# A change to a kernel

A Trainium2 kernel in raw Bass. Each change is traced through the code before it is run; then its result is given, and at the end why.

## The kernel

This version passes the check below. Parts that the changes do not touch are left out, as marked.

~~~python
from contextlib import ExitStack, contextmanager
import numpy as np
import concourse.bass as bass
from concourse import mybir
from concourse.alu_op_type import AluOpType as ALU
F32 = mybir.dt.float32
F32R = mybir.dt.float32r
BF16 = mybir.dt.bfloat16
I32 = mybir.dt.int32
U32 = mybir.dt.uint32
ACT = mybir.ActivationFunctionType
AX_X = mybir.AxisListType.X
P = 128
B, L, D = 8, 256, 1024
TILES = B * L // P
KD = D // P
# ... lines 17 to 36 left out
def at_least(eng, sem, n):
    if not isinstance(n, int) or n > 0:
        eng.wait_ge(sem, n)
# ... lines 40 to 65 left out
    for at in (p + 0.5, L - 0.5 - p):
# ... lines 67 to 78 left out
def lag_attention(nc, x, ctx, gate, tables, Wq, Wq_home, X, scales_after, produced):
    C = 512
    with ExitStack() as ctx_:
        def sb(name, shape, dt=F32):
            return ctx_.enter_context(nc.sbuf_tensor("la_" + name, shape, dt))
        held = ctx_.enter_context(phase_semaphores(nc, reuse=True))
        def sem(name):
            return held("la_" + name)
# ... lines 87 to 98 left out
        spare = sb("spare", [P, 1])
# ... lines 100 to 192 left out
        def _(pool):
# ... lines 194 to 231 left out
            def step(on, due):
                before2, before, now, after, next2 = on(-2), on(-1), on(0), on(1), on(2)
# ... lines 234 to 250 left out
        def _(act):
# ... lines 252 to 296 left out
            def step(on, due):
                now, after, next2 = on(0), on(1), on(2)
# ... lines 299 to 322 left out
        def _(dve):
# ... lines 324 to 387 left out
            def add(u, b, h, j):
# ... lines 389 to 397 left out
            def step(on, due):
                before2, before, now, after = on(-2), on(-1), on(0), on(1)
# ... lines 400 to 425 left out
        def _(pe):
# ... lines 427 to 476 left out
            def step(on, due):
                before, now, after = on(-1), on(0), on(1)
# ... lines 479 to 493 left out
EXPERTS, INTER = 16, 112
UP_COLS = 2 * INTER
MAX_TILES = 2 * B * L // P + EXPERTS
ROW_TILES = MAX_TILES + 4
class BatchScale:
    LINKS = 2
    STEPS = 8
    def __init__(self, nc, ctx, tag):
        def sb(name, shape):
            return ctx.enter_context(nc.sbuf_tensor(f"{tag}_{name}", shape, F32))
# ... lines 504 to 507 left out
        self.var, self.root, self.power, self.eps, self.step, self.spare, self.less, self.half, self.more, self.now, self.other, self.one = (small[:, i, :] for i in range(12))
        self.scale, self.shift = (sb(n, [P, TILES]) for n in ("scale", "shift"))
    def signal_with(self, sem):
        self.chain, self.var_ready, self.set, self.links, self.taken, self.ready = (
            sem(f"{self.tag}_{n}") for n in ("chain", "var_ready", "set", "links", "taken", "ready"))
# ... lines 513 to 516 left out
    def on_pool(self, pool, b, n=None):
# ... lines 518 to 535 left out
        pool.tensor_tensor(self.shift[:, bass.ds(2 * b, 2)], self.var, self.now, ALU.mult).then_inc(self.ready, 1)
        pool.wait_ge(self.ready, n + 1)
    def variance(self, dve, X, b, n=None):
# ... lines 539 to 544 left out
        last.then_inc(self.chain, 1)
        dve.wait_ge(self.chain, n + 1)
# ... lines 547 to 551 left out
EARLY = 7
# ... lines 553 to 561 left out
def route(nc, gate_wT, X, norm, normal, listed, slots, weights, first_tile, Wk, W, M32, bk, bq,
          shift, key_bias, constant):
    with ExitStack() as ctx:
        def sb(name, shape, dt=F32):
            return ctx.enter_context(nc.sbuf_tensor("rt_" + name, shape, dt))
        held = ctx.enter_context(phase_semaphores(nc))
        def sem(name):
            return held("rt_" + name)
        RING = 4
        bank = [ctx.enter_context(nc.psum_tensor(f"rt_bank{i}", [P, 512], F32)) for i in range(8)]
        xn = sb("xn", [P, RING, D])
# ... lines 573 to 576 left out
        before = sb("before", [P, P])
        ones = sb("ones", [P, P])
# ... lines 579 to 593 left out
        part = sb("part", [P, 2, TILES * 2])
# ... lines 595 to 604 left out
        s = {n: sem(n) for n in names}
        stored = [sem(f"stored{i}") for i in range(RING)]
        norm.signal_with(sem)
        block = ctx.enter_context(nc.Block())
        @block.sync
        def _(sp):
# ... lines 611 to 613 left out
            def load_part(k):
                sp.dma_start(W[1][:, k, :], Wk[k * P:(k + 1) * P, :]).then_inc(s["wk_in"], 16)
            load_part(0)
            for t in range(TILES):
                sp.wait_ge(s["xn_ready"], t + 1)
                sp.dma_start(normal[t * P:(t + 1) * P, :], xn[:, t % RING, :]).then_inc(stored[t % RING], 16)
# ... lines 620 to 624 left out
        def _(pool):
            pool.memset(ones[:], 1.0).then_inc(s["one"], 1)
            pool.wait_ge(s["one"], 1)
            pool.affine_select(out=ident[:], in_=ones[:], compare_op=ALU.is_equal, fill=0.0, base=0,
                               pattern=[[-1, P]], channel_multiplier=1).then_inc(s["consts"], 1)
            pool.affine_select(out=before[:], in_=ones[:], compare_op=ALU.is_gt, fill=0.0, base=0,
                               pattern=[[1, P]], channel_multiplier=-1).then_inc(s["consts"], 1)
            pool.iota(expert_i[:], pattern=[[1, EXPERTS]], base=0, channel_multiplier=0,
                      allow_small_or_imprecise_dtypes=True).then_inc(s["consts"], 1)
            pool.iota(token[:], pattern=[[P, TILES]], base=0, channel_multiplier=1,
                      allow_small_or_imprecise_dtypes=True).then_inc(s["consts"], 1)
            pool.iota(count_i[:], pattern=[[1, P]], base=0, channel_multiplier=0,
                      allow_small_or_imprecise_dtypes=True).then_inc(s["consts"], 1)
# ... lines 638 to 640 left out
        def _(act):
            def normalise(t):
# ... lines 643 to 647 left out
                act.activation(xn[:, t % RING, :], X[:, t, :], ACT.Identity, scale=norm.scale[:, t:t + 1],
                               bias=norm.shift[:, t:t + 1]).then_inc(s["xn_ready"], 1)
            normalise(0)
            normalise(1)
            for t in range(TILES):
# ... lines 653 to 657 left out
                act.activation(xnT[t % 2][:, 0:4, :].rearrange("p a b -> p (a b)"), bank[2 * (t % 2)][:], ACT.Copy).then_inc(s["xnT_act"], 1)
            act.wait_ge(s["gap_ready"], 1)
            act.activation(gap[:], gap[:], ACT.Exp).then_inc(s["ex_ready"], 1)
            for n in range(EARLY):
                if n == EARLY - 1:
                    act.wait_ge(s["key_sum"], 1)
                    for c in (0, 2):
                        act.activation(key_bias[:, :, c], key_sum[:], ACT.Copy).then_inc(s["key_hi"], 1)
                act.wait_ge(s["m_pe"], n + 1)
                act.activation(merged_part(M32, n), bank[n % 4][:], ACT.Copy).then_inc(s["m_out"], 1)
        @block.vector
        def _(dve):
# ... lines 670 to 674 left out
            dve.tensor_reduce(b_sum[:], bb[:], AX_X, ALU.add).then_inc(s["dot"], 1)
            def weigh(v, k):
                w, factor, total = W[v][:, k, :], b_raw[:, v, k:k + 1], by_bias[:, v, :]
# ... lines 678 to 691 left out
            def link(ins):
                nonlocal n
                n += 1
                ins.then_inc(s["chain"], 1)
                dve.wait_ge(s["chain"], n)
# ... lines 697 to 703 left out
            dve.tensor_tensor(gap[:], top[:, :, 1], top[:, :, 0], ALU.subtract).then_inc(s["gap_ready"], 1)
            link(last)
            link(dve.tensor_copy(chosen[:], top_at[:, :, 0:2]))
            dve.wait_ge(s["consts"], 3)
            experts = expert_i[:, :].unsqueeze(1).broadcast_to([P, TILES, EXPERTS])
# ... lines 709 to 712 left out
            dve.tensor_tensor(both[:], is_k[0][:], is_k[1][:], ALU.add).then_inc(s["chain"], 1)
# ... lines 714 to 742 left out
            dve.wait_ge(s["consts"], 5)
# ... lines 744 to 750 left out
            for g in range(2):
                some = slice(g * TILES, (g + 1) * TILES)
                dve.tensor_tensor(row_hot[:, some, :], count_i[:].unsqueeze(1).broadcast_to([P, TILES, P]),
                                  part[:, 0, some].unsqueeze(2).broadcast_to([P, TILES, P]), ALU.is_equal).then_inc(s["hot"], 1)
# ... lines 755 to 766 left out
        def _(pe):
            pe.wait_ge(s["consts"], 3)
# ... lines 769 to 772 left out
            def sums():
                pe.wait_ge(s["chain"], 6)
                flat = both[:].rearrange("p t e -> p (t e)")
                pe.matmul(bank[5][:, 0:TILES * EXPERTS], ones[:], flat, start=True, stop=True)
# ... lines 777 to 782 left out
            def columns():
                pe.wait_ge(s["by_bias"], 2 * KD)
                pe.wait_ge(s["dot"], 2)
                for v in range(2):
                    for i in range(KD):
                        pe.matmul(bank[7][:, v * KD + i:v * KD + i + 1], by_bias[:, v, i * P:(i + 1) * P], ones[:, 0:1], start=True, stop=True)
                pe.matmul(bank[7][:, 2 * KD:2 * KD + 1], ones[:], b_sum[:], start=True, stop=True).then_inc(s["columns"], 1)
# ... lines 790 to 809 left out
            pe.wait_ge(s["wk_in"], 16 * KD)
            for n in range(EARLY):
                if n == SUMS_AT:
                    sums()
                if n == LIST_AT:
                    lists()
                if n == EARLY - 1:
# ... lines 817 to 823 stand in the diff
            return ctx.enter_context(nc.sbuf_tensor("ex_" + name, shape, dt))
        def sem(name):
            return held("ex_" + name)
        bank = [ctx.enter_context(nc.psum_tensor(f"ex_bank{i}", [P, 512], F32)) for i in range(8)]
        SLOTS = 3
        merged_bank = [6, 7, 4, 5]
        gu = sb("gu", [P, SLOTS, KD * UP_COLS])
        dn = sb("dn", [INTER, SLOTS, D])
        small = sb("small", [P, 4], I32)
        current, nought, spare = small[:, 0:2], small[:, 2:3], small[:, 3:4]
        xr = sb("xr", [P, 2, D])
        xT = sb("xT", [P, KD, P])
        sg = sb("sg", [INTER, P])
        hT = sb("hT", [INTER, P])
# ... lines 838 to 850 stand in the diff
            def load(e):
                slot = e % SLOTS
                sp.dma_start(gu[:, slot, :], gate_up[e]).then_inc(w_in[slot], 16)
# ... lines 854 to 859 stand in the diff
                    row = sp.snap(g * P)
                    sp.wait_ge(s["y_dve"], g + 2)
                    sp.dma_start(produced[bass.ds(row, P), :], y[:]).then_inc(s["y_st"], 16)
                if e + SLOTS < EXPERTS:
                    load(e + SLOTS)
            sp.wait_ge(s["all_stored"], 1)
        @block.gpsimd
        def _(pool):
            pool.memset(ident[:], 1.0).then_inc(s["one"], 1)
            pool.wait_ge(s["one"], 1)
            pool.affine_select(out=ident[:], in_=ident[:], compare_op=ALU.is_equal, fill=0.0, base=0,
                               pattern=[[-1, P]], channel_multiplier=1).then_inc(s["consts"], 1)
            made = [0]
            def gather(g, half):
                made[0] += 2
                if isinstance(g, int):
                    reached = made[0] - 1
                else:
                    reached = 2 * g + 1
                pool.tensor_tensor(current[:, half:half + 1], listed[:, bass.ds(g, 1)], nought[:], ALU.add).then_inc(s["current"], 1)
                pool.wait_ge(s["current"], reached)
                pool.tensor_tensor(spare[:], nought[:], nought[:], ALU.add).then_inc(s["current"], 1)
                pool.indirect_dma_start(out=xr[:, half, :], out_offset=None, in_=normal,
                                        in_offset=bass.IndirectOffsetOnAxis(ap=current[:, half:half + 1], axis=0)).then_inc(arrived[half], 16)
            def landed(g, half, n):
                pool.wait_ge(arrived[half], 16 * n)
                pool.nop().then_inc(s["rows_ready"], 1)
            pool.memset(nought[:], 0).then_inc(s["one"], 1)
            pool.wait_ge(s["one"], 2)
            gather(0, 0)
            gather(1, 1)
            landed(0, 0, 1)
            total = pool.value_load(first_tile[0:1, EXPERTS:EXPERTS + 1], min_val=1, max_val=MAX_TILES)
            with pool.Fori(0, total, 2) as g:
                pool.wait_ge(s["rows_held"], g + 1)
                gather(g + 2, 0)
                landed(g + 1, 1, g // 2 + 1)
                pool.wait_ge(s["rows_held"], g + 2)
                gather(g + 3, 1)
                landed(g + 2, 0, g // 2 + 2)
            pool.wait_ge(arrived[1], ((total + 1) // 2) * 16 + 16)
            pool.nop().then_inc(s["rows_ready"], 1)
        @block.scalar
        def _(act):
# ... lines 904 to 924 stand in the diff
        def _(dve):
# ... lines 926 to 933 stand in the diff
                at_least(dve, s["turned"], 2 * g)
                dve.tensor_copy(xs, xr[:, bass.ds(g % 2, 1), :].rearrange("p o d -> p (o d)")).then_inc(s["rows_held"], 1)
            dve.wait_ge(s["m_pe"], 2 * KD - EARLY)
            hold(0)
# ... lines 938 to 952 stand in the diff
            def turn(g):
                pe.wait_ge(s["rows_held"], g + 1)
                for k in range(KD):
                    m = pe.transpose(bank[2 + k // 4][:, (k % 4) * P:(k % 4 + 1) * P], xs[:, k * P:(k + 1) * P], ident[:])
                    if k % 4 == 3:
                        m.then_inc(s["turned"], 1)
            for n in range(EARLY, 2 * KD):
                at_least(pe, s["m_out"], n - EARLY - 3)
                merged_product(pe, bank[merged_bank[n % 4]][:], W, n).then_inc(s["m_pe"], 1)
            pe.wait_ge(s["m_out"], 2 * KD - EARLY)
            turn(0)
            for e in range(EXPERTS):
# ... lines 965 to 967 left out
                with pe.Fori(lo, hi) as g:
                    pe.wait_ge(s["xT_act"], g + 1)
                    for half, done in enumerate(("gate_done", "up_done")):
                        for k in range(KD):
                            if half == 0 and k == 4:
                                pe.wait_ge(s["xT_dve"], g + 1)
                            at = k * UP_COLS + half * INTER
                            m = pe.matmul(bank[half][0:INTER, 0:P], gu[:, slot, at:at + INTER], xT[:, k, :], start=(k == 0), stop=(k == KD - 1))
                            if half == 1 and k == KD // 2 - 1:
                                m.then_inc(s["up_half"], 1)
                        m.then_inc(s[done], 1)
                    turn(g + 1)
                    pe.wait_ge(s["hT_ready"], g + 1)
                    pe.wait_ge(s["y_act"], g + 1)
                    pe.wait_ge(s["y_dve"], g + 1)
                    for i in range(2):
# ... lines 984 to 991 stand in the diff
        def pair(name, shape):
            return [sb(name + "_hi", shape, F32R), sb(name + "_lo", shape, F32R)]
        held = ctx.enter_context(phase_semaphores(nc, reuse=True))
        def sem(name):
            return held("xa_" + name)
        bank = [ctx.enter_context(nc.psum_tensor(f"xa_bank{i}", [P, 512], F32)) for i in range(8)]
        norm = BatchScale(nc, ctx, "ln")
        norm.signal_with(sem)
        after.signal_with(sem)
        got = ffn.rows
        gates = sb("gates", [P, 3])
        tg_ffn, tg, half_constant = gates[:, 0:1], gates[:, 1:2], gates[0:2, 2:3]
        row_gate = weights[:].rearrange("p t k -> p (t k)")
# ... lines 1005 to 1018 stand in the diff
        ident = sb("ident", [P, P])
        row = pair("row", [2, L])
        ones = sb("ones", [2, P], F32R)
# ... lines 1022 to 1041 stand in the diff
            sp.dma_start(tg_ffn, column(ffn_gate, 0)).then_inc(s["gate_in"], 16)
            def load_turned(b):
                at_least(sp, s["g_pe"], KD * b)
                sp.dma_start(fT[:], features_T[b:b + 1].rearrange("o (k p) t -> p (o k) t", p=P)).then_inc(s["fT_in"], 16)
# ... lines 1046 to 1052 stand in the diff
                if b + 1 < B:
                    load_turned(b + 1)
                load_rows(b)
            sp.wait_ge(s["combined"], 4 * B)
            for i in range(2):
                sp.dma_start(got[i][:], ffn.smooth_rows[i]).then_inc(ffn.rows_in[i], 16)
        @block.gpsimd
        def _(pool):
            pool.memset(nought, 0).then_inc(s["nought"], 1)
# ... lines 1062 to 1085 stand in the diff
            gather(1, 2)
            gather(1, 3)
            for b in range(B):
                if b == 1:
                    for i in range(2):
                        pool.dma_start(ffn.held[i][:].rearrange("p (k n) -> p k n", k=KD),
                                       ffn.weights[i].rearrange("(k p) n -> p k n", p=P)).then_inc(ffn.weights_in, 16)
                if b + 1 < B:
                    norm.on_pool(pool, b + 1)
                for i in range(4):
                    if b + 2 < B:
                        gather(b + 2, i)
# ... lines 1098 to 1108 stand in the diff
                act.wait_ge(s["row_pe"], b + 1)
                at_least(act, s["s_pe"], b)
                act.activation(row[0][:], row_bank, ACT.Identity, bias=half_constant).then_inc(s["row_hi"], 1)
            def g_out(b, m):
                act.wait_ge(s["g_pe"], KD * b + m + 1)
                at_least(act, s["s_pe"], b)
                act.activation(G[:, m, :], bank[2 + m % 2][:, 0:L], ACT.Identity, bias=shift[:, m:m + 1]).then_inc(s["g_out"], 1)
            def normalise(b):
# ... lines 1117 to 1119 left out
                at_least(act, s["gains"], 3 * b)
                for j in range(2):
                    tile = 2 * b + j
                    act.activation(xn[:, j, :], X[:, tile, :], ACT.Identity, scale=norm.scale[:, tile:tile + 1],
                                   bias=norm.shift[:, tile:tile + 1]).then_inc(s["xn_ready"], 1)
            def rows_out(b):
                at_least(act, s["s_pe"], b)
                for j in range(2):
# ... lines 1128 to 1142 stand in the diff
            row_high(0)
            for m in range(KD):
                if m == 6:
                    normalise(0)
                g_out(0, m)
            rows_out(0)
            features_high(1)
            for b in range(B):
                for j in range(2):
                    act.wait_ge(s["maxed"], 2 * b + j + 1)
                    act.activation(prob[:, j, :], bank[4 + j][:, 0:L], ACT.Exp, scale=SCORE_SCALE,
# ... lines 1154 to 1159 left out
                at_least(act, s["out_pe"], 4 * b)
                act.activation(pT[:].rearrange("p a b -> p (a b)"), bank[4][:], ACT.Copy).then_inc(s["pT_out"], 1)
# ... lines 1162 to 1167 left out
                if b + 2 < B:
                    features_high(b + 2)
        @block.vector
        def _(dve):
            dve.wait_ge(s["tg_done"], 2)
            dve.tensor_scalar(row_gate, row_gate, tg_ffn, None, ALU.mult).then_inc(s["row_gate"], 1)
            dve.tensor_scalar(half_constant, constant[0:2, :], 0.5, None, ALU.mult).then_inc(s["row_gate"], 1)
# ... lines 1175 to 1189 stand in the diff
                at_least(dve, s["s_pe"], b)
                dve.scalar_tensor_tensor(out=row[1][:], in0=row_bank, scalar=half_constant,
                                         in1=row[0][:].bitcast(F32), op0=ALU.add, op1=ALU.subtract).then_inc(s["row_lo"], 1)
            def rows_out(b):
                at_least(dve, s["s_pe"], b)
                for j in range(2):
# ... lines 1196 to 1211 stand in the diff
            combine(1, 1)
            rows_out(0)
            combine(1, 2)
            combine(1, 3)
            features_low(1)
            for b in range(B):
                dve.wait_ge(s["s_pe"], b + 1)
                for j in range(2):
                    last = dve.tensor_reduce(row_max[:, j:j + 1], bank[4 + j][:, 0:L], AX_X, ALU.max)
                last.then_inc(s["chain"], 1)
                dve.wait_ge(s["chain"], b + 1)
# ... lines 1223 to 1226 left out
                dve.tensor_reduce(row_sum, prob, AX_X, ALU.add).then_inc(s["gains"], 1)
                dve.wait_ge(s["gains"], 3 * b + 1)
                dve.reciprocal(row_sum, row_sum).then_inc(s["gains"], 1)
                dve.wait_ge(s["gains"], 3 * b + 2)
                dve.tensor_scalar(row_gain, row_sum, tg, None, ALU.mult).then_inc(s["gains"], 1)
                if b + 1 < B:
                    dve.wait_ge(s["combined"], 4 * (b + 2))
                    norm.variance(dve, X, b + 1)
                if b + 2 < B:
                    for i in range(4):
                        combine(b + 2, i)
                if b + 1 < B:
                    rows_out(b + 1)
                dve.wait_ge(s["gains"], 3 * b + 3)
                for i in range(4):
                    j, h = i // 2, i % 2
                    dve.wait_ge(s["out_pe"], 4 * b + i + 1)
                    x = X[:, 2 * b + j, h * 512:(h + 1) * 512]
                    dve.scalar_tensor_tensor(out=x, in0=bank[out_bank[i]][:], scalar=row_gain[:, j:j + 1], in1=x,
                                             op0=ALU.mult, op1=ALU.add).then_inc(s["added"], 1)
                if b + 2 < B:
                    features_low(b + 2)
                dve.wait_ge(s["added"], 4 * b + 4)
# ... lines 1250 to 1259 stand in the diff
                        mm = pe.transpose(bank[turned_bank[2 * j + k // 4]][:, (k % 4) * P:(k % 4 + 1) * P],
# ... lines 1261 to 1267 stand in the diff
                                       start=(k == 0 and part == 0), stop=(k == KD - 1 and part == 1))
                mm.then_inc(s["row_pe"], 1)
            def g_block(b, m):
# ... lines 1271 to 1280 stand in the diff
                mm.then_inc(s["g_pe"], 1)
            def scores(b):
                pe.wait_ge(s["xT_act"], 2 * b + 2)
# ... lines 1284 to 1289 stand in the diff
                    for m in range(KD):
                        pe.matmul(bank[4 + j][:, 0:L], xT[:, m, j * P:(j + 1) * P], G[:, m, :], start=(m == 0), stop=False)
                    for part in range(2):
                        mm = pe.matmul(bank[4 + j][:, 0:L], ones[:], row[part][:], start=False, stop=(part == 1))
                mm.then_inc(s["s_pe"], 1)
            def turn_shares(b):
                pe.wait_ge(s["exped"], 2 * b + 2)
                for j in range(2):
                    for i in range(2):
                        mm = pe.transpose(bank[4][:, i * L + j * P:i * L + (j + 1) * P], prob[:, j, i * P:(i + 1) * P], ident[:])
                mm.then_inc(s["p_turned"], 1)
            def outputs(b):
                pe.wait_ge(s["pT_out"], b + 1)
                pe.wait_ge(s["f_in"], 16 * (b + 1))
                for i in range(4):
# ... lines 1305 to 1309 left out
                    mm.then_inc(s["out_pe"], 1)
# ... lines 1311 to 1331 left out
def row(vector):
    return vector.rearrange("(a b) -> a b", a=1).partition_broadcast(P).rearrange("p a b -> p (a b)")
class Loaded:
    def __init__(self, nc, ctx, weights, smooth_rows):
        self.weights, self.smooth_rows = weights, smooth_rows
        def sb(name, shape, dt):
            return ctx.enter_context(nc.sbuf_tensor("ffn_" + name, shape, dt, side="right"))
        self.held = [sb(f"w{i}", [P, KD * HIDDEN], BF16) for i in range(2)]
        self.rows = [sb(f"row{i}", [P, D], F32) for i in range(2)]
        self.weights_in = ctx.enter_context(nc.semaphore("ffn_weights_in"))
        self.rows_in = [ctx.enter_context(nc.semaphore(f"ffn_rows_in{i}")) for i in range(2)]
def quantised_ffn(nc, ffn, w_down_T, s_gate, s_up, s_down, inv_inter, gate, X, norm, out):
    KH = HIDDEN // P
    with ExitStack() as ctx:
        def sb(name, shape, dt=F32):
            return ctx.enter_context(nc.sbuf_tensor("qf_" + name, shape, dt))
        held = ctx.enter_context(phase_semaphores(nc))
        def sem(name):
            return held("qf_" + name)
# ... lines 1351 to 1378 left out
        s = {n: sem(n) for n in names}
        vec_in = [sem(f"vec_in{i}") for i in range(6)]
# ... lines 1381 to 1393 left out
        def _(sp):
            sp.dma_start(tg[:], column(gate, 1)).then_inc(s["gate_in"], 16)
            def load_row(i, t, v):
                sp.dma_start(t[:], row(v)).then_inc(vec_in[i], 16)
# ... lines 1398 to 1402 left out
            with sp.Fori(0, TILES) as t:
                sp.wait_ge(s["added"], t + 1)
                sp.dma_start(ov[bass.ds(t, 1)].rearrange("o p d -> p (o d)"), final[:]).then_inc(s["stored"], 16)
            sp.wait_ge(s["stored"], 16 * TILES)
        @block.gpsimd
        def _(pool):
            pool.memset(minus_magic[:], -MAGIC).then_inc(s["consts"], 1)
            pool.memset(plus_magic[:], MAGIC).then_inc(s["consts"], 1)
            pool.memset(ident[:], 1.0).then_inc(s["one"], 1)
            pool.wait_ge(s["one"], 1)
            pool.affine_select(out=ident[:], in_=ident[:], compare_op=ALU.is_equal, fill=0.0, base=0,
                               pattern=[[-1, P]], channel_multiplier=1).then_inc(s["consts"], 1)
            pool.dma_start(w_d[:].rearrange("p (k n) -> p k n", k=KH), w_down_T.rearrange("(k p) n -> p k n", p=P)).then_inc(s["w_d_in"], 16)
            for i in range(2):
                pool.wait_ge(ffn.rows_in[i], 16)
            def step(on):
# ... lines 1419 to 1424 left out
                if e is not None:
                    pool.wait_ge(s["y_ready"], 2 * e + 2)
                    at_least(pool, s["stored"], 16 * e)
                    pool.tensor_tensor(final[:], y[:], tile_of(X, e), ALU.add).then_inc(s["added"], 1)
# ... lines 1429 to 1436 left out
        def _(act):
            act.wait_ge(s["gate_in"], 16)
            act.activation(tg[:], tg[:], ACT.Tanh).then_inc(s["tg_done"], 1)
            act.wait_ge(s["consts"], 3)
            def step(on):
# ... lines 1442 to 1464 left out
                if a is not None:
                    at_least(act, s["xg_ready"], a)
                    at_least(act, s["xu_ready"], a)
                    act.activation(xf[:], tile_of(X, a), ACT.Identity,
                                   scale=norm.scale[:, bass.ds(a, 1)], bias=norm.shift[:, bass.ds(a, 1)]).then_inc(s["xf_ready"], 1)
            pipeline(act, step)
        @block.vector
        def _(dve):
            def step(on):
# ... lines 1474 to 1502 left out
                if a is not None:
                    for i, ready in enumerate(("xg_ready", "xu_ready")):
                        dve.wait_ge(s[ready], a + 1)
                        dve.tensor_reduce(peak[:, i:i + 1], xs[i][:], AX_X, ALU.max, apply_absolute_value=True).then_inc(s["chain"], 1)
                    dve.wait_ge(s["chain"], 3 * a + 2)
                    dve.tensor_scalar(scale_x[:, bass.ds(a, 1), :].rearrange("p o c -> p (o c)"), peak[:], 1.0 / QMAX, 1e-8, ALU.mult, ALU.max)
                    dve.tensor_scalar(scale_now[:], peak[:], 1.0 / QMAX, 1e-8, ALU.mult, ALU.max).then_inc(s["chain"], 1)
                    dve.wait_ge(s["chain"], 3 * a + 3)
# ... lines 1511 to 1521 left out
        def _(pe):
            pe.wait_ge(s["consts"], 3)
            def step(on):
                f, m, d = on(1), on(0), on(-1)
                if isinstance(m, int) and m == 0:
                    pe.wait_ge(ffn.weights_in, 32)
# ... lines 1528 to 1549 left out
                if d is not None:
                    pe.wait_ge(s["qh_ready"], d + 1)
                    for i in range(2):
                        for k in range(KH):
                            mm = pe.matmul(bank[7 - i][:], q_h[:, k, :], w_d[:, k * D + i * 512:k * D + (i + 1) * 512],
# ... lines 1555 to 1557 left out
OUTPUT = (B, L, D)
def build(nc, x, ctx, ctx_T, g_xattn, g_ffn, router_T, gate_up, down, Wq, bq, Wk, bk, w_gate_T, w_up_T, w_down_T,
          s_gate, s_up, s_down, inv_gate, inv_up, inv_inter, tables, out):
    normal = nc.dram_tensor("normal", (TILES * P, D), F32, kind="Internal").ap()
    produced = nc.dram_tensor("produced", (MAX_TILES * P, D), F32, kind="Internal").ap()
    with ExitStack() as stack:
        def sb(name, shape, dt=F32):
            return stack.enter_context(nc.sbuf_tensor(name, shape, dt))
        shift = sb("shift", [P, KD])
        key_bias = sb("key_bias", [P, KD, 4], F32R)
        constant = sb("constant", [P, 1])
        X = sb("X", [P, TILES, D])
        running = BatchScale(nc, stack, "running_ln")
        with ExitStack() as projection:
            def with_guest(name, guest):
                at = -(-nc.sbuf_base // 32) * 32
                owner = projection.enter_context(nc.sbuf_tensor(name, [P, KD, D], F32R))
                return owner, nc.alloc_sbuf_tensor_at(guest, [P, KD, D], F32, offset=at)
            M_hi, Wq_home = with_guest("M_hi", "Wq")
            lag_attention(nc, x, ctx, g_xattn, tables, Wq, Wq_home, X, running, produced)
            M_lo, M32 = with_guest("M_lo", "M32")
            slots = projection.enter_context(nc.sbuf_tensor("slots", [P, TILES, 2], U32))
            weights = projection.enter_context(nc.sbuf_tensor("weights", [P, TILES, 2], F32))
# ... lines 1581 to 1592 stand in the diff
    from concourse.bass_utils import run_bass_kernel_spmd
    nc = bacc.Bacc("TRN2", target_bir_lowering=False, num_devices=1)
    def by_expert(w):
        return w.reshape(EXPERTS, INTER, KD, P).transpose(0, 3, 2, 1)
    def columns(v):
        return v.reshape(KD, P).T
    a = {name: np.asarray(value) for name, value in inputs.items()}
    laid_out = {
        "x": mirrored(a["x"]), "ctx": mirrored(a["ctx_4096"]), "ctx_T": mirrored(a["ctx_4096"]).transpose(0, 2, 1),
        "g_xattn": a["g_xattn"], "g_ffn": a["g_ffn"], "router_T": a["L0_ffn_gate_w"].T,
        "gate_up": np.concatenate([by_expert(a["L0_ffn_g"]), by_expert(a["L0_ffn_u"])], -1).reshape(EXPERTS, P, KD * UP_COLS),
        "down": a["L0_ffn_d"].reshape(D, EXPERTS, INTER).transpose(1, 2, 0),
        "Wq": a["L1_xattn_Wq"], "bq": columns(a["L1_xattn_bq"]), "Wk": a["L1_xattn_Wk"], "bk": columns(a["L1_xattn_bk"]),
        "w_gate_T": a["L1_ffn_w_gate"].T, "w_up_T": a["L1_ffn_w_up"].T, "w_down_T": a["L1_ffn_w_down"].T,
        "s_gate": a["L1_ffn_s_wgate"], "s_up": a["L1_ffn_s_wup"], "s_down": a["L1_ffn_s_wdown"],
        "inv_gate": a["L1_ffn_inv_gate"], "inv_up": a["L1_ffn_inv_up"], "inv_inter": a["L1_ffn_inv_inter"],
# ... lines 1609 to 1618 left out
~~~

## The check

Each version is built for the chip and then run in the instruction-level simulator with its race detector on. The run must end, and the outputs must be finite and agree with the reference within bounds. A version can fail by a data race, a semaphore race, a deadlock, NaN or inf, wrong values, a read of memory that it has not written, or a refusal by the build. The simulator fills memory that was never written with NaN and refuses most reads of bytes that still belong to an earlier tile.

## Change 1, to the kernel above

~~~diff
--- before.py
+++ after.py
@@ -817,7 +817,7 @@
                     columns()
                 at_least(pe, s["m_out"], n - 3)
                 merged_product(pe, bank[n % 4][:], W, n).then_inc(s["m_pe"], 1)
-def experts(nc, gate_up, down, normal, listed, produced, first_tile, W, M32):
+def experts(nc, gate_up, down, normal, listed, produced, first_tile, W, M32, M, features_T, fT, fT_parts):
     with ExitStack() as ctx:
         held = ctx.enter_context(phase_semaphores(nc))
         def sb(name, shape, dt=F32):
@@ -838,13 +838,18 @@
         y, xs = W[1][:, 0, :], W[1][:, 1, :]
         ident = sb("ident", [P, P])
         names = """one consts current rows_ready rows_held turned xT_act xT_dve gate_done up_half up_done silu_done hT_ready down_done
-                   m_pe m_out y_act y_dve y_st all_stored""".split()
+                   m_pe m_out m_hi fT_in fT_hi y_act y_dve y_st all_stored""".split()
         s = {n: sem(n) for n in names}
         arrived = [sem(f"arrived{i}") for i in range(2)]
         w_in = [sem(f"w_in{i}") for i in range(SLOTS)]
         block = ctx.enter_context(nc.Block())
         def bounds(eng, e):
             return [eng.value_load(first_tile[0:1, e + i:e + i + 1], min_val=i, max_val=MAX_TILES) for i in range(2)]
+        BESIDE = KD + 4
+        def merged_columns(m):
+            return (slice(None), slice(None), slice(m * P, (m + 1) * P))
+        def features_part(i):
+            return (slice(None), slice(2 * i, 2 * i + 2))
         @block.sync
         def _(sp):
             sp.nop().then_inc(s["y_st"], 16)
@@ -854,6 +859,8 @@
                 sp.dma_start(dn[:, slot, :], down[e]).then_inc(w_in[slot], 16)
             for e in range(SLOTS):
                 load(e)
+            sp.wait_ge(s["m_pe"], 2 * KD - EARLY)
+            sp.dma_start(fT[:], features_T[0:1].rearrange("o (k p) t -> p (o k) t", p=P)).then_inc(s["fT_in"], 16)
             for e in range(EXPERTS):
                 lo, hi = bounds(sp, e)
                 with sp.Fori(lo, hi) as g:
@@ -904,21 +911,32 @@
             act.nop().then_inc(s["y_act"], 1)
             def rows_out(g):
                 act.wait_ge(s["turned"], 2 * g + 1)
-                if not isinstance(g, int):
-                    act.wait_ge(s["up_half"], g)
+                at_least(act, s["up_half"], g)
                 act.activation(xT[:, 0:4, :].rearrange("p a b -> p (a b)"), bank[2][:], ACT.Copy).then_inc(s["xT_act"], 1)
             for n in range(EARLY, 2 * KD):
                 act.wait_ge(s["m_pe"], n - EARLY + 1)
                 act.activation(merged_part(M32, n), bank[merged_bank[n % 4]][:], ACT.Copy).then_inc(s["m_out"], 1)
             rows_out(0)
             total = act.value_load(first_tile[0:1, EXPERTS:EXPERTS + 1], min_val=1, max_val=MAX_TILES)
-            with act.Fori(0, total) as g:
+            def tile(g):
                 act.wait_ge(s["gate_done"], g + 1)
                 act.activation(sg[:], bank[0][0:INTER, 0:P], ACT.Silu).then_inc(s["silu_done"], 1)
                 rows_out(g + 1)
+                if isinstance(g, int) and g < KD:
+                    part = merged_columns(g)
+                    act.activation(M[0][part], M32[part], ACT.Copy).then_inc(s["m_hi"], 1)
+                elif isinstance(g, int):
+                    part = features_part(g - KD)
+                    act.wait_ge(s["fT_in"], 16)
+                    act.activation(fT_parts[0][part], fT[part], ACT.Copy).then_inc(s["fT_hi"], 1)
                 act.wait_ge(s["down_done"], g + 1)
                 act.wait_ge(s["y_st"], 16 * g + 16)
                 act.activation(y[:, 0:512], bank[4][:], ACT.Copy).then_inc(s["y_act"], 1)
+            act.wait_ge(s["m_out"], 2 * KD - EARLY)
+            for g in range(BESIDE):
+                tile(g)
+            with act.Fori(BESIDE, total) as g:
+                tile(g)
             act.wait_ge(s["y_st"], total * 16 + 16)
             act.activation(sg[:, 0:1], ident[0:INTER, 0:1], ACT.Copy).then_inc(s["all_stored"], 1)
         @block.vector
@@ -926,8 +944,7 @@
             dve.nop().then_inc(s["y_dve"], 1)
             def rows_out(g):
                 dve.wait_ge(s["turned"], 2 * g + 2)
-                if not isinstance(g, int):
-                    dve.wait_ge(s["up_done"], g)
+                at_least(dve, s["up_done"], g)
                 dve.tensor_copy(xT[:, 4:8, :].rearrange("p a b -> p (a b)"), bank[3][:]).then_inc(s["xT_dve"], 1)
             def hold(g):
                 dve.wait_ge(s["rows_ready"], g + 1)
@@ -938,15 +955,27 @@
             rows_out(0)
             hold(1)
             total = dve.value_load(first_tile[0:1, EXPERTS:EXPERTS + 1], min_val=1, max_val=MAX_TILES)
-            with dve.Fori(0, total) as g:
+            def tile(g):
                 dve.wait_ge(s["silu_done"], g + 1)
                 dve.wait_ge(s["up_done"], g + 1)
                 dve.tensor_tensor(hT[:], sg[:], bank[1][0:INTER, 0:P], ALU.mult).then_inc(s["hT_ready"], 1)
                 rows_out(g + 1)
                 hold(g + 2)
+                if isinstance(g, int) and g < KD:
+                    part = merged_columns(g)
+                    dve.wait_ge(s["m_hi"], g + 1)
+                    dve.tensor_tensor(M[1][part], M32[part], M[0][part].bitcast(F32), ALU.subtract)
+                elif isinstance(g, int):
+                    part = features_part(g - KD)
+                    dve.wait_ge(s["fT_hi"], g - KD + 1)
+                    dve.tensor_tensor(fT_parts[1][part], fT[part], fT_parts[0][part].bitcast(F32), ALU.subtract)
                 dve.wait_ge(s["down_done"], g + 1)
                 dve.wait_ge(s["y_act"], g + 2)
                 dve.tensor_copy(y[:, 512:1024], bank[5][:]).then_inc(s["y_dve"], 1)
+            for g in range(BESIDE):
+                tile(g)
+            with dve.Fori(BESIDE, total) as g:
+                tile(g)
         @block.tensor
         def _(pe):
             pe.wait_ge(s["consts"], 1)
@@ -984,8 +1013,8 @@
                         m = pe.matmul(bank[4 + i][:], hT[:], dn[:, slot, i * 512:(i + 1) * 512], start=True, stop=True)
                     m.then_inc(s["down_done"], 1)
 SCORE_SCALE = float(D) ** -0.5
-def context_attention(nc, produced, slots, weights, ffn_gate, features, features_T, M32, M, shift, key_bias, constant, gate, X,
-                      after, ffn):
+def context_attention(nc, produced, slots, weights, ffn_gate, features, features_T, M, shift, key_bias, constant, gate, X,
+                      after, ffn, xn, xT, fT, fT_parts):
     with ExitStack() as ctx:
         def sb(name, shape, dt=F32):
             return ctx.enter_context(nc.sbuf_tensor("xa_" + name, shape, dt))
@@ -1005,14 +1034,7 @@
         small_u = sb("small_u", [P, 4], U32)
         at = [small_u[:, i:i + 1] for i in range(2)]
         spare, nought = (small_u[:, i:i + 1] for i in (2, 3))
-        xn = sb("xn", [P, 2, D])
-        xT = sb("xT", [P, KD, L])
         G = sb("G", [P, KD, L])
-        fT_high = sb("fT_high", [P, KD, L], F32R)
-        at_low = -(-nc.sbuf_base // 32) * 32
-        fT_low = sb("fT_low", [P, KD, L], F32R)
-        fT = nc.alloc_sbuf_tensor_at("xa_fT", [P, KD, L], F32, offset=at_low)
-        fT_parts = [fT_high, fT_low]
         f = sb("f", [P, 2, D])
         pT = sb("pT", [P, 2, L])
         prob = xn[:, 0, 0:2 * L].rearrange("p (j l) -> p j l", j=2)
@@ -1022,20 +1044,16 @@
         small = sb("small", [P, 4, 2])
         row_max, bias, row_sum, row_gain = (small[:, i, :] for i in range(4))
         names = """gate_in consts one tg_done xn_ready turned xT_act xT_dve g_pe g_out s_pe maxed exped p_turned pT_out
-                   out_pe added nought at combined row_gate row_pe row_hi row_lo ones m_hi m_lo m_lo_pool fT_in fT_hi fT_lo f_in chain gains""".split()
+                   out_pe added nought at combined row_gate row_pe row_hi row_lo ones fT_in fT_hi fT_lo f_in chain gains""".split()
         s = {n: sem(n) for n in names}
         arrived = [sem(f"arrived{i}") for i in range(2)]
+        arrived_first = [sem(f"arrived_first{i}") for i in range(2)]
         block = ctx.enter_context(nc.Block())
         turned_bank = [0, 1, 6, 7]
         out_bank = [4, 5, 2, 3]
         row_bank = bank[7][0:2, 0:L]
-        POOL_LOW = 5
-        def merged_columns(m):
-            return (slice(None), slice(None), slice(m * P, (m + 1) * P))
-        def merged_low(eng, m):
-            part = merged_columns(m)
-            eng.wait_ge(s["m_hi"], m + 1)
-            return eng.tensor_tensor(M[1][part], M32[part], M[0][part].bitcast(F32), ALU.subtract)
+        def landing(b, i):
+            return xn[:, i - 2, :] if b == 0 and i >= 2 else got[i % 2][:]
         @block.sync
         def _(sp):
             sp.dma_start(tg, column(gate, 1)).then_inc(s["gate_in"], 16)
@@ -1046,7 +1064,6 @@
             def load_rows(b):
                 at_least(sp, s["out_pe"], 4 * b)
                 sp.dma_start(f[:], features[b:b + 1].rearrange("o (j p) d -> p (o j) d", p=P)).then_inc(s["f_in"], 16)
-            load_turned(0)
             load_rows(0)
             load_turned(1)
             for b in range(1, B):
@@ -1062,24 +1079,24 @@
             pool.wait_ge(s["nought"], 1)
             def gather(b, i):
                 n = 4 * b + i
-                at_least(pool, s["combined"], n - 1)
+                if b > 0:
+                    pool.wait_ge(s["combined"], i + 1 if b == 1 and i < 2 else n - 1)
                 pool.tensor_tensor(at[i % 2], slots[:].rearrange("p t k -> p (t k)")[:, bass.ds(n, 1)], nought, ALU.add).then_inc(s["at"], 1)
                 pool.wait_ge(s["at"], 2 * n + 1)
                 pool.tensor_tensor(spare, nought, nought, ALU.add).then_inc(s["at"], 1)
-                pool.indirect_dma_start(out=got[i % 2][:], out_offset=None, in_=produced,
-                                        in_offset=bass.IndirectOffsetOnAxis(ap=at[i % 2], axis=0)).then_inc(arrived[i % 2], 16)
-            gather(0, 0)
-            gather(0, 1)
+                pool.indirect_dma_start(out=landing(b, i), out_offset=None, in_=produced,
+                                        in_offset=bass.IndirectOffsetOnAxis(ap=at[i % 2], axis=0)).then_inc(
+                    arrived_first[i % 2] if b == 0 and i >= 2 else arrived[i % 2], 16)
+            for i in range(4):
+                if i >= 2:
+                    pool.wait_ge(arrived[i % 2], 16)
+                gather(0, i)
             pool.memset(ident[:], 1.0).then_inc(s["one"], 1)
             pool.wait_ge(s["one"], 1)
             pool.affine_select(out=ident[:], in_=ident[:], compare_op=ALU.is_equal, fill=0.0, base=0,
                                pattern=[[-1, P]], channel_multiplier=1).then_inc(s["consts"], 1)
             norm.prepare(pool)
             after.prepare(pool)
-            gather(0, 2)
-            gather(0, 3)
-            for m in range(POOL_LOW, KD):
-                merged_low(pool, m).then_inc(s["m_lo_pool"], 1)
             gather(1, 0)
             gather(1, 1)
             norm.on_pool(pool, 0)
@@ -1098,11 +1115,8 @@
                 after.on_pool(pool, b)
         @block.scalar
         def _(act):
-            def merged_high(m):
-                part = merged_columns(m)
-                act.activation(M[0][part], M32[part], ACT.Copy).then_inc(s["m_hi"], 1)
             def features_high(b):
-                act.wait_ge(s["fT_in"], 16 * (b + 1))
+                act.wait_ge(s["fT_in"], 16 * b)
                 for i in range(4):
                     act.activation(fT_parts[0][:, 2 * i:2 * i + 2, :], fT[:, 2 * i:2 * i + 2, :], ACT.Copy).then_inc(s["fT_hi"], 1)
             def row_high(b):
@@ -1128,15 +1142,9 @@
                     act.wait_ge(s["turned"], 2 * b + j + 1)
                     act.activation(xT[:, 0:4, j * P:(j + 1) * P], bank[turned_bank[2 * j]][:].rearrange("p (k t) -> p k t", k=4),
                                    ACT.Copy).then_inc(s["xT_act"], 1)
-            for m in range(3):
-                merged_high(m)
             act.wait_ge(s["gate_in"], 32)
             act.activation(tg_ffn, tg_ffn, ACT.Tanh).then_inc(s["tg_done"], 1)
             act.activation(tg, tg, ACT.Tanh).then_inc(s["tg_done"], 1)
-            merged_high(3)
-            features_high(0)
-            for m in range(4, KD):
-                merged_high(m)
             act.wait_ge(s["consts"], 1)
             act.wait_ge(s["row_gate"], 2)
             act.activation(ones[:], ident[0:2, :], ACT.Identity, scale=0.0, bias=1.0).then_inc(s["ones"], 1)
@@ -1175,15 +1183,18 @@
             dve.wait_ge(s["row_gate"], 2)
             def combine(b, i):
                 n = 4 * b + i
-                dve.wait_ge(arrived[i % 2], 16 * (2 * b + i // 2 + 1))
+                if b == 0:
+                    dve.wait_ge(arrived[i] if i < 2 else arrived_first[i - 2], 16)
+                else:
+                    dve.wait_ge(arrived[i % 2], 16 * (2 * b + i // 2))
                 at_least(dve, s["combined"], n)
                 x = X[:, bass.ds(2 * b + i // 2, 1), :].rearrange("p o d -> p (o d)")
-                dve.scalar_tensor_tensor(out=x, in0=got[i % 2][:], scalar=row_gate[:, bass.ds(n, 1)], in1=x,
+                dve.scalar_tensor_tensor(out=x, in0=landing(b, i), scalar=row_gate[:, bass.ds(n, 1)], in1=x,
                                          op0=ALU.mult, op1=ALU.add).then_inc(s["combined"], 1)
             def features_low(b):
                 for i in range(4):
                     part = (slice(None), slice(2 * i, 2 * i + 2))
-                    dve.wait_ge(s["fT_hi"], 4 * b + i + 1)
+                    dve.wait_ge(s["fT_hi"], 4 * (b - 1) + i + 1)
                     dve.tensor_tensor(fT_parts[1][part], fT[part], fT_parts[0][part].bitcast(F32), ALU.subtract).then_inc(s["fT_lo"], 1)
             def row_low(b):
                 dve.wait_ge(s["row_hi"], b + 1)
@@ -1196,16 +1207,9 @@
                     dve.wait_ge(s["turned"], 2 * b + j + 1)
                     dve.tensor_copy(xT[:, 4:8, j * P:(j + 1) * P],
                                     bank[turned_bank[2 * j + 1]][:].rearrange("p (k t) -> p k t", k=4)).then_inc(s["xT_dve"], 1)
-            for m in range(3):
-                merged_low(dve, m).then_inc(s["m_lo"], 1)
-            combine(0, 0)
-            merged_low(dve, 3).then_inc(s["m_lo"], 1)
-            features_low(0)
-            combine(0, 1)
-            merged_low(dve, 4).then_inc(s["m_lo"], 1)
-            combine(0, 2)
-            combine(0, 3)
             row_low(0)
+            for i in range(4):
+                combine(0, i)
             dve.wait_ge(s["combined"], 4)
             norm.variance(dve, X, 0)
             combine(1, 0)
@@ -1250,10 +1254,9 @@
                 after.variance(dve, X, b)
         @block.tensor
         def _(pe):
-            pe.wait_ge(s["consts"], 1)
-            pe.wait_ge(s["ones"], 1)
             def turn(b):
                 pe.wait_ge(s["row_lo"], b + 1)
+                pe.wait_ge(s["consts"], 1)
                 for j in range(2):
                     pe.wait_ge(s["xn_ready"], 2 * b + j + 1)
                     for k in range(KD):
@@ -1261,7 +1264,7 @@
                                           xn[:, j, k * P:(k + 1) * P], ident[:])
                     mm.then_inc(s["turned"], 1)
             def row_term(b):
-                pe.wait_ge(s["fT_lo"], 4 * b + 4)
+                at_least(pe, s["fT_lo"], 4 * b)
                 for k in range(KD):
                     for part in range(2):
                         mm = pe.matmul(row_bank, key_bias[:, k, 2 * part:2 * part + 2], fT_parts[part][:, k, :],
@@ -1271,10 +1274,7 @@
                 at_least(pe, s["g_out"], KD * b + m - 1)
                 if m < 2:
                     at_least(pe, s["added"], 4 * (b - 1))
-                pe.wait_ge(s["fT_lo"], 4 * b + 4)
-                if b == 0:
-                    pe.wait_ge(s["m_lo"], min(m + 1, POOL_LOW))
-                    at_least(pe, s["m_lo_pool"], m + 1 - POOL_LOW)
+                at_least(pe, s["fT_lo"], 4 * b)
                 for k in range(KD):
                     mm = split_product(pe, bank[2 + m % 2][:, 0:L], [M[part][:, k, m * P:(m + 1) * P] for part in range(2)],
                                        [fT_parts[part][:, k, :] for part in range(2)], k == 0, k == KD - 1)
@@ -1284,6 +1284,7 @@
                 pe.wait_ge(s["xT_dve"], 2 * b + 2)
                 pe.wait_ge(s["g_out"], KD * (b + 1))
                 pe.wait_ge(s["row_lo"], b + 1)
+                pe.wait_ge(s["ones"], 1)
                 at_least(pe, s["pT_out"], b)
                 for j in range(2):
                     at_least(pe, s["added"], 4 * (b - 1) + j + 1)
@@ -1581,12 +1582,18 @@
             first_tile = projection.enter_context(nc.sbuf_tensor("first_tile", [P, EXPERTS + 1], I32))
             with ExitStack() as lists:
                 listed = lists.enter_context(nc.sbuf_tensor("listed", [P, ROW_TILES], I32))
+                at = -(-nc.sbuf_base // 32) * 32
                 W = [Wq_home, lists.enter_context(nc.sbuf_tensor("Wk", [P, KD, D], F32))]
+                def quarter(name, i, dt=F32):
+                    return nc.alloc_sbuf_tensor_at(name, [P, KD, L], dt, offset=at + i * 2 * D * 4)
+                xn = W[1][:, 0:2, :]
+                fT, fT_parts, xT = quarter("fT", 1), [quarter("fT_high", 2, F32R), quarter("fT_low", 1, F32R)], quarter("xT", 3)
                 route(nc, router_T, X, running, normal, listed, slots, weights, first_tile, Wk, W, M32, bk, bq,
                       shift, key_bias, constant)
-                experts(nc, gate_up, down, normal, listed, produced, first_tile, W, M32)
-            ffn = Loaded(nc, stack, (w_gate_T, w_up_T), (row(inv_gate), row(inv_up)))
-            context_attention(nc, produced, slots, weights, g_ffn, ctx, ctx_T, M32, [M_hi, M_lo], shift, key_bias, constant, g_xattn, X, running, ffn)
+                experts(nc, gate_up, down, normal, listed, produced, first_tile, W, M32, [M_hi, M_lo], ctx_T, fT, fT_parts)
+                ffn = Loaded(nc, stack, (w_gate_T, w_up_T), (row(inv_gate), row(inv_up)))
+                context_attention(nc, produced, slots, weights, g_ffn, ctx, ctx_T, [M_hi, M_lo], shift, key_bias, constant, g_xattn, X, running, ffn,
+                                  xn, xT, fT, fT_parts)
         quantised_ffn(nc, ffn, w_down_T, s_gate, s_up, s_down, inv_inter, g_ffn, X, running, out)
 def kernel(**inputs):
     import concourse.bacc as bacc
~~~

### Trace

**Step 1. The hunks in order.**
- `experts` gains the arguments M, features_T, fT and fT_parts.
- It gains the semaphores m_hi, fT_in and fT_hi, plus `BESIDE = KD + 4` = 12.
- SP adds a DMA into fT after `m_pe >= 2 * KD - EARLY` = 9.
- ACT and DVE peel 12 static tiles ahead of `Fori(BESIDE, total)`. Each peeled tile carries a split of M32 (g 0..7) or of fT (g 8..11).
- `context_attention` loses its own xn, xT, fT, fT_high and fT_low, and the semaphores m_hi, m_lo and m_lo_pool. It gains `arrived_first[2]` and `landing`.
- SP drops `load_turned(0)`.
- Pool: `gather` has new waits, a new destination and a new semaphore. The four gathers of batch 0 move ahead of ident.
- ACT and DVE drop the M and batch 0 feature work, and counts shift by one batch.
- PE drops its opening waits. `consts` moves into `turn` and `ones` into `scores`.
- The build section overlays xn, fT/fT_low, fT_high and xT on Wk, and keeps `lists` open longer.

**Step 2. Do the overlays collide?** Wk holds 8*1024*4 = 32768 bytes per partition and each quarter holds 8*256*4 = 8192. Offsets are 0 (xn, and also y and xs of experts), 8192 (fT and fT_low), 16384 (fT_high) and 24576 (xT). They fill Wk exactly. y and xs stay in quarter 0, so the fT DMA during experts touches neither.

**Step 3. Is Wk still read when fT arrives?** PE raises m_pe for n = 7..15, nine times, and SP waits for 9. The last product has finished reading W[1] by then. M_hi overlays Wq. ACT writes M[0] only after `act.wait_ge(s["m_out"], 2 * KD - EARLY)`, and the ninth m_out follows the ninth m_pe. Wq is free too.

**Step 4. The splits in place.** At tile 0 ACT copies M32 columns 0..127 to M_hi and m_hi becomes 1. DVE waits for 1, then overwrites the same columns as M_lo. Tile 7 does columns 896..1023 at m_hi 8. For tile 8, ACT waits for fT_in 16, writes fT_high part 0 and raises fT_hi to 1; DVE waits for `g - KD + 1` = 1. Tile 11 uses 4. ACT reads only other parts meanwhile. All operands are SBUF and both engines may write there. The DVE results carry no increment; their readers are in the next block. The block's closing code is not printed.

**Step 5. Peeled loop counts.** `rows_out(0)` skips up_half and up_done, since `at_least` drops 0. Tile 0 calls `rows_out(1)`, which waits for turned 3 and up_half 1, as the loop did. Tile 11 waits for gate_done 12 and y_st 192; the loop then starts at 12. There are 4096 routed rows, so total is at least 32 and 12 never passes it. Tile g of DVE needs m_hi from ACT's tile g. That needs turned for g+1, which needs the hold of g+1 made in DVE's tile g-1. No cycle exists.

**Step 6. Context counts without batch 0 features.** `load_turned(1)` waits for g_pe 8 and brings fT_in to 16. `features_high(1)` waits for 16*1. `features_low(1)` waits for fT_hi 1..4, and PE's batch 1 for fT_lo 4. For b = 7 they are g_pe 56, fT_in 112, fT_hi 28 and fT_lo 28. fT_high is overwritten only after the load that follows all g_pe of the previous batch. These close on matching numbers.

**Step 7. The moved PE waits.** `row_term(0)` and `g_block(0, m)` read key_bias, M and the feature parts, all written in earlier blocks. The transposes in `turn` follow the consts wait, and `scores` waits for ones before reading it. Pool reaches ident after two arrival waits that need only its own DMAs, so ACT's consts wait is met. DVE's `row_low(0)` needs row_hi, which needs row_pe and consts. No combine stands in front of those, so no deadlock appears.

**Step 8. The landings in xn.** `gather(0, 2)` and `gather(0, 3)` fill xn[:,0] and xn[:,1]. Combine reads them after `arrived_first`. The variance waits for combined 4, and xn is rewritten in `normalise(0)`, whose opening lines are left out. The y stores from quarter 0 ended in the previous block through all_stored.

**Step 9. Arrival counts.** arrived[0] reaches 16 with (0,0), 32 with (1,0) and 48 with (1,2). `combine(1, 0)` waits for 16*2 and `combine(1, 2)` for 16*3. At b = 7, i = 3, arrived[1] must reach 16*15: one for batch 0 plus two for each of seven batches. These agree.

**Step 10. What protects the got buffers?** `gather(1, 0)` writes got[0] and waits for combined 1, so `combine(0, 0)` has read it. `gather(1, 1)` waits for 2, which covers got[1]. `gather(1, 2)` waits for 5, which covers `combine(1, 0)`. The data destinations are safe.

**Step 11. What protects the index columns `at`?** There are only two. `gather(0, 2)` reuses at[0], and the new `pool.wait_ge(arrived[i % 2], 16)` proves DMA (0,0) complete first. `gather(0, 3)` does the same for at[1]. DMA (0,2) then takes its offsets from at[0] and signals arrived_first[0]. Next, `gather(1, 0)` has n = 4, waits for combined 1, and its tensor_tensor writes at[0]. Does combined 1 imply that DMA (0,2) is finished? `combine(0, 0)` waits for arrived[0] 16 only. Before it DVE has row_hi, row_gate and tg_done, none of which depends on arrived_first. Before the change the threshold was n-1 = 3, so `combine(0, 2)` had proved that arrival. Now nothing printed orders the overwrite after the DMA. `norm.prepare` and `after.prepare` are left out, but neither receives arrived_first.

**Step 12. The same for the other column.** `gather(1, 1)` rewrites at[1] after combined 2, while DMA (0,3) is known complete only through arrived_first[1], which feeds `combine(0, 3)`. The hazard repeats. Could queue order save it? The Trainium skill says the Q7 cores generate a Pool DMA's descriptors, but gives no point before completion at which the index operand may be reused; the ordering it offers is the completion semaphore. If the index read counts as part of the Pool instruction, the hazard vanishes. The two alternating columns and the arrival wait before (0,2) fit a read that lasts until completion.

**Step 13. Space.** The four removed tensors free 32 KiB and Wk keeps 32 KiB. The growth is `listed`, 52*4 = 208 bytes. HIDDEN is not printed, so no total is formed.

**Step 14. Weighing.** The overlays, peeled loops and shifted counts close. What stands is the write of at[0] in `gather(1, 0)`, and of at[1] in `gather(1, 1)`, against the index reads of DMAs (0,2) and (0,3). Only combined 1 and 2 guard them, and neither follows those DMAs. The forecast is that the detector reports a data race there, with doubt only about when the index read is taken to end.

Verdict before the run: it fails with a data race (chance of passing: 40 in 100).

### Result

The version failed with a data race.

~~~text
RaceCondition: Single-core race (core 0)
WRITE(xa_small_u) without proper synchronization with prior op READ(xa_small_u) that updates xa_arrived_first0 to 16, but this WRITE only waited on xa_arrived_first0 >= 0.
Prior Instruction I-6064 :  PL DMACopy out=[dt.float32@Wk_set:[[8192, 128], [1, 1024]]] in=[dt.float32@produced_set:[[1024, 6144], [1, 1024]], dt.uint32@xa_small_u_set:[[4, 128], [1, 1]], R[Pool_last_index_6062]] queue=qPoolDynamic mode=Copy oob_is_err=True cce_op=AluOpType.bypass single_packet=False ant_dge_precooked=False  update:S[xa_arrived_first0]+=16
Current Instruction I-6090 :  PL TensorTensor wait:S[xa_combined]>=1 out=[dt.uint32@xa_small_u_set:[[4, 128], [1, 1]]] in=[dt.uint32@slots_set+4:[[32, 128], [1, 1]], dt.uint32@xa_small_u_set+3:[[4, 128], [1, 1]]] op=AluOpType.add  update:S[xa_at]++1
~~~

## Trying a fix

Steps 11 and 12 found this: I-6090, the `tensor_tensor` of `gather(1, 0)` on `xa_small_u`, waits for `xa_combined` 1 but never for I-6064, DMA (0,2), on `xa_arrived_first0`. `gather(1, 1)` has the same slip on `arrived_first[1]`. Each needs its own arrival wait of 16.

~~~diff
--- before.py
+++ after.py
@@ -1082,4 +1082,6 @@
                 if b > 0:
                     pool.wait_ge(s["combined"], i + 1 if b == 1 and i < 2 else n - 1)
+                if b == 1 and i < 2:
+                    pool.wait_ge(arrived_first[i], 16)
                 pool.tensor_tensor(at[i % 2], slots[:].rearrange("p t k -> p (t k)")[:, bass.ds(n, 1)], nought, ALU.add).then_inc(s["at"], 1)
                 pool.wait_ge(s["at"], 2 * n + 1)
~~~

Both index columns are now rewritten only after DMAs (0,2) and (0,3) complete. Each `arrived_first` semaphore receives one increment of 16, already issued by Pool, so the waits add no cycle. From `gather(1, 2)` on, the `combined` threshold proves the needed arrival. The remaining risk is a hidden second fault, such as the unsignalled DVE splits across the block boundary or the omitted opening lines of `normalise`. Chance of passing: 84 in 100.

The patched version passed the check.

The patched version passes, so the race on the index column is gone and the added waits stop nothing; it was not run on a chip. The patch cures the fault at both columns, though no run tested the wait for `at[1]` alone. It gives up part of the early start: `gather(1, 0)` can no longer overlap DMA (0,2), nor `gather(1, 1)` DMA (0,3). The forecast's doubt about `normalise` rested on left-out lines.

## Why change 1 failed

The rule that decides the case comes from the message: the checker lets the index read of an indirect DMA last until the DMA's completion is proved, here by a wait on its completion semaphore. Before the change, `n - 1` = 3 gave `gather(1, 0)` that order through `combine(0, 2)`, and 4 gave it to `gather(1, 1)` through `combine(0, 3)`. Whether a chip is harmed is unclear: the Trainium skill has Q7 cores computing the descriptors of a Pool DMA, which leaves open how early the index is read.

The trace in hindsight. Step 11 decided it, and what it says of the thresholds holds. Step 1's list is loose in one line: `gather(0, 0)` and `gather(0, 1)` already stood ahead of ident, so only `gather(0, 2)` and `gather(0, 3)` move. The result settles step 12's doubt about how long the index read counts: for the checker, until the completion is waited for. Step 12's second hazard, on `at[1]`, follows from the same counts though the message names only the first write; the patched version guards both. Steps 4, 8 and 11 touched left-out lines (closing code, the opening of `normalise`, the `prepare` calls) and said so; the patched version, which keeps them, raises no complaint there.

To carry over. When a change lowers a wait before an indirect DMA or gives some transfers a new completion semaphore, check the reuse of the index column as well as the data buffer. The waits before the reuse must still imply completion of the last DMA that read that column.
